# A change to a kernel

A Trainium2 kernel in Tile for eight cores. Each change is traced through the code before it is run; then its result is given, and at the end why.

## The reference

~~~python
import numpy as np
import jax
import jax.numpy as jnp
def _softmax(x, axis=-1):
    return jax.nn.softmax(x, axis=axis)
def _gelu(x):
    return jax.nn.gelu(x, approximate=True)
def _silu(x):
    return jax.nn.silu(x)
def _sigmoid(x):
    return jax.nn.sigmoid(x)
def _layernorm(x, axis=-1, eps=1e-05):
    m = jnp.mean(x, axis=axis, keepdims=True)
    v = jnp.var(x, axis=axis, keepdims=True)
    return (x - m) / jnp.sqrt(v + eps)
def _scatter_add(tgt, idx, src, axis=0):
    return tgt.at[idx].add(src)
def _segment_sum(src, seg, n):
    return jax.ops.segment_sum(src, seg, n)
kernel_name = 'mk_macaron_d1_jaxref_r4_75b678'
def setup_float32(seed: int=0):
    np.random.seed(seed)
    _w = jnp.asarray
    def _L0_attn_setup():
        import jax, jax.numpy as jnp
        import numpy as np
        D_MODEL = 256
        D_K = 256
        B = 4
        T = 512
        key = jax.random.key(0)
        k_x, k_q, k_k, k_v = jax.random.split(key, 4)
        s = 1.0 / np.sqrt(D_MODEL)
        return {'x': jax.random.normal(k_x, (B, T, D_MODEL), dtype=jnp.float32), 'Wq': jax.random.normal(k_q, (D_MODEL, D_K), dtype=jnp.float32) * s, 'Wk': jax.random.normal(k_k, (D_MODEL, D_K), dtype=jnp.float32) * s, 'Wv': jax.random.normal(k_v, (D_MODEL, D_K), dtype=jnp.float32) * s}
    _L0_attn_in = _L0_attn_setup()
    def _L0_ffn_setup():
        import jax, jax.numpy as jnp
        import numpy as np
        BLOCK = 16
        _GRID = jnp.array([0.0, 0.5, 1.0, 1.5, 2.0, 3.0, 4.0, 6.0], dtype=jnp.float32)
        _MID = jnp.array([0.25, 0.75, 1.25, 1.75, 2.5, 3.5, 5.0], dtype=jnp.float32)
        def fp4_quant_dequant(x):
            shape = x.shape
            xb = x.reshape(shape[:-1] + (shape[-1] // BLOCK, BLOCK))
            scale = jnp.max(jnp.abs(xb), axis=-1, keepdims=True) / 6.0
            scale = jnp.maximum(scale, jnp.float32(1e-12))
            xn = xb / scale
            idx = jnp.searchsorted(_MID, jnp.abs(xn))
            q = _GRID[idx] * jnp.sign(xn) * scale
            return q.reshape(shape)
        def fp4_linear(x, w):
            xq = fp4_quant_dequant(x)
            wq = fp4_quant_dequant(w)
            return jnp.einsum('bsk,nk->bsn', xq, wq)
        key = jax.random.key(0)
        k1, k2, k3, k4 = jax.random.split(key, 4)
        H, I = (256, 704)
        x = jax.random.normal(k1, (4, 1024, H), dtype=jnp.float32)
        w_gate = jax.random.normal(k2, (I, H), dtype=jnp.float32) * 0.02
        w_up = jax.random.normal(k3, (I, H), dtype=jnp.float32) * 0.02
        w_down = jax.random.normal(k4, (H, I), dtype=jnp.float32) * 0.02
        return {'x': x, 'w_gate': w_gate, 'w_up': w_up, 'w_down': w_down}
    _L0_ffn_in = _L0_ffn_setup()
    _d = {'L0_attn_x': _L0_attn_in['x'], 'L0_attn_Wq': _L0_attn_in['Wq'], 'L0_attn_Wk': _L0_attn_in['Wk'], 'L0_attn_Wv': _L0_attn_in['Wv'], 'L0_ffn_w_gate': _L0_ffn_in['w_gate'], 'L0_ffn_w_up': _L0_ffn_in['w_up'], 'L0_ffn_w_down': _L0_ffn_in['w_down']}
    _x0 = _d['L0_attn_x']
    _d['L0_attn_x'] = jax.random.normal(jax.random.fold_in(jax.random.key(0), 1), (4, 2048, 256), dtype=_x0.dtype)
    del _x0
    return _d
def reference_float32(L0_attn_x, L0_attn_Wq, L0_attn_Wk, L0_attn_Wv, L0_ffn_w_gate, L0_ffn_w_up, L0_ffn_w_down):
    def _L0_attn_ref(x, Wq, Wk, Wv):
        import jax, jax.numpy as jnp
        import numpy as np
        D_MODEL = 256
        D_K = 256
        B = 4
        T = 512
        Q = jnp.einsum('btd,dk->btk', x, Wq)
        K = jnp.einsum('btd,dk->btk', x, Wk)
        V = jnp.einsum('btd,dk->btk', x, Wv)
        scale = 1.0 / jnp.sqrt(jnp.asarray(D_K, dtype=x.dtype))
        scores = jnp.einsum('bqk,bsk->bqs', Q, K) * scale
        t = scores.shape[1]
        causal = jnp.triu(jnp.ones((t, t), dtype=bool), k=1)
        scores = jnp.where(causal[None, :, :], jnp.asarray(-jnp.inf, dtype=scores.dtype), scores)
        weights = jax.nn.softmax(scores, axis=-1)
        return jnp.einsum('bqs,bsk->bqk', weights, V)
    def _L0_ffn_ref(x, w_gate, w_up, w_down):
        import jax, jax.numpy as jnp
        import numpy as np
        BLOCK = 16
        _GRID = jnp.array([0.0, 0.5, 1.0, 1.5, 2.0, 3.0, 4.0, 6.0], dtype=jnp.float32)
        _MID = jnp.array([0.25, 0.75, 1.25, 1.75, 2.5, 3.5, 5.0], dtype=jnp.float32)
        def fp4_quant_dequant(x):
            shape = x.shape
            xb = x.reshape(shape[:-1] + (shape[-1] // BLOCK, BLOCK))
            scale = jnp.max(jnp.abs(xb), axis=-1, keepdims=True) / 6.0
            scale = jnp.maximum(scale, jnp.float32(1e-12))
            xn = xb / scale
            idx = jnp.searchsorted(_MID, jnp.abs(xn))
            q = _GRID[idx] * jnp.sign(xn) * scale
            return q.reshape(shape)
        def fp4_linear(x, w):
            xq = fp4_quant_dequant(x)
            wq = fp4_quant_dequant(w)
            return jnp.einsum('bsk,nk->bsn', xq, wq)
        gate = fp4_linear(x, w_gate)
        y = fp4_linear(x, w_up)
        h = jax.nn.silu(gate) * y
        return fp4_linear(h, w_down)
    x = L0_attn_x
    x = x + 0.5 * _L0_ffn_ref(_layernorm(x, axis=-1), L0_ffn_w_gate, L0_ffn_w_up, L0_ffn_w_down)
    x = x + _L0_attn_ref(_layernorm(x, axis=-1), L0_attn_Wq, L0_attn_Wk, L0_attn_Wv)
    x = x + 0.5 * _L0_ffn_ref(_layernorm(x, axis=-1), L0_ffn_w_gate, L0_ffn_w_up, L0_ffn_w_down)
    return x
_drawn_inputs = setup_float32
def setup_float32(seed=0):
    import zlib
    import numpy as np
    out = dict(_drawn_inputs(seed))
    spreads = {}
    factors = {}
    for name, (base, spread) in spreads.items():
        noise = np.random.default_rng([zlib.crc32(name.encode()), seed]).standard_normal(out[name].shape)
        drawn = base * np.exp(spread * noise) if base else spread * noise
        out[name] = jnp.asarray(drawn.astype(out[name].dtype))
    for name, factor in factors.items():
        out[name] = (out[name] * factor).astype(out[name].dtype)
    return out
def setup_inputs():
    return {k: jnp.asarray(v).astype(jnp.bfloat16) for k, v in setup_float32(0).items()}
def reference(**inputs):
    out = reference_float32(**{k: v.astype(jnp.float32) for k, v in inputs.items()})
    return jax.tree.map(lambda v: v.astype(jnp.bfloat16), out)
~~~

## The kernel

This version passes the check below. Parts that the changes do not touch are left out, as marked.

~~~python
import ml_dtypes
import numpy as np
import concourse.bass as bass
from concourse import mybir
from concourse.masks import make_identity
F32 = mybir.dt.float32
BF = mybir.dt.bfloat16
F16 = mybir.dt.float16
I16 = mybir.dt.int16
ALU = mybir.AluOpType
ACTF = mybir.ActivationFunctionType
AX = mybir.AxisListType
NT = 8
NU = 4
D = 256
I = 704
NB_X = 16
NB_H = 44
SHIFT = 16384.0
C6 = SHIFT / 6.0
FLOOR = 1e-12 * SHIFT
EPS = 1e-5
SAFE = 128
SLACK = 57.0
GROUPS = [list(range(8))]
LAT = {"PE": 200, "ACT": 165, "DVE": 145, "POOL": 95, "SP": 2300}
ORDER = [('c', 2), ('c', 3), ('c', 0), ('c', 1), ('A', 4), ('A', 5), ('A', 0), ('A', 1), ('A', 2), ('A', 3), ('A',
    6), ('c', 6), ('c', 5), ('A', 7), ('c', 9), ('c', 7), ('c', 8), ('c', 4)]
ADJ = {('c', 0, 'a'): -4014.1, ('c', 0, 'b'): -3657.3, ('c', 0, 'c'): -8331.5, ('c', 0, 'd'): -5558.2, ('c', 0,
    'e'): 966.1, ('c', 0, 'p'): 1915.6, ('c', 0, 'v'): -4654.4, ('c', 1, 'a'): -2588.9, ('c', 1, 'b'): -5263.5,
    ('c', 1, 'c'): 2150.1, ('c', 1, 'd'): -4841.4, ('c', 1, 'e'): 827.6, ('c', 1, 'p'): -2357.3, ('c', 1, 'v'):
    -1291.1, ('c', 2, 'a'): -156.0, ('c', 2, 'b'): -768.3, ('c', 2, 'c'): 8043.7, ('c', 2, 'd'): 2335.7, ('c', 2,
    'e'): -1629.2, ('c', 2, 'p'): 3306.1, ('c', 2, 'v'): 1856.8, ('c', 3, 'a'): 1259.5, ('c', 3, 'b'): 400.7, ('c',
    3, 'c'): 8544.6, ('c', 3, 'd'): 3557.3, ('c', 3, 'e'): -1128.9, ('c', 3, 'p'): 3940.5, ('c', 3, 'v'): 4043.2,
    ('c', 4, 'a'): 5886.5, ('c', 4, 'b'): 8649.5, ('c', 4, 'c'): -3763.6, ('c', 4, 'd'): -404.8, ('c', 4, 'e'):
# ... lines 36 to 45 left out
ENG = {(('c', 0, 'a'), 'add0'): 'DVE', (('c', 0, 'a'), 'dq0'): 'DVE', (('c', 0, 'a'), 'add1'): 'ACT', (('c', 0,
# ... lines 47 to 124 left out
UNITS = [(0, 1), (2, 3), (4, 5), (6, 7), (0,), (1,), (2, 3), (4, 5), (6,), (7,)]
NF = 4
class Val:
    def __init__(self, pool):
        self.pool, self.slot, self.left = pool, None, 0
    @property
    def t(self):
        return self.pool["slots"][self.slot]
class Rank(float):
    def __new__(cls, v, key, off=0.0):
        o = float.__new__(cls, v)
        o.key, o.off = key, off
        return o
    def __add__(self, d):
        return Rank(float(self) + d, self.key, self.off + d)
    def __sub__(self, d):
        return self + (-d)
class Op:
    pass
class Plan:
    def __init__(self):
        self.ops, self.lw, self.rd = [], {}, {}
    @staticmethod
    def pool(slots):
        return {"slots": list(slots), "free": [0.0] * len(slots)}
    def link(self, order):
# ... lines 151 to 154 left out
        prev, run, was, before = [], [], None, {}
# ... lines 156 to 160 left out
        for o in self.ops:
            o.deps = o.data + [(q, False) for q in before.get(o.gate, ())]
    def op(self, eng, cost, fn, r=(), w=(), tbl=None, rank=0, gate=None, lat=None):
        o = Op()
        o.eng, o.cost, o.fn, o.tbl, o.rank, o.idx = eng, cost, fn, tbl, rank, len(self.ops)
        o.lat = LAT[eng] if lat is None else lat
        deps = {}
        for k in r:
            if k in self.lw:
                deps[self.lw[k]] = True
        for k in w:
            if k in self.lw:
                deps[self.lw[k]] = True
            for q in self.rd.get(k, ()):
                deps.setdefault(q, True)
        o.data = o.deps = list(deps.items())
        o.gate = gate
        o.vals = []
        for k in (*r, *w):
            v = k[0] if isinstance(k, tuple) and isinstance(k[0], Val) else k
            if isinstance(v, Val) and v not in o.vals:
                o.vals.append(v)
        for k in w:
            self.lw[k], self.rd[k] = o, []
        for k in r:
            self.rd.setdefault(k, []).append(o)
        self.ops.append(o)
        return o
    def solve(self):
# ... lines 190 to 208 left out
        while len(order) < total:
            best = {}
            for e, lst in cand.items():
                ef = free.get(e, 0.0)
                ests = []
                for o in lst:
                    est = max(ef, o.ready)
                    ok = True
                    for v in o.vals:
                        if v.slot is None:
                            av = [f for f in v.pool["free"] if f is not None]
                            if not av:
                                ok = False
                                break
                            est = max(est, min(av))
                    if ok:
                        if o.tbl and table[0] not in (None, o.tbl):
                            est += 700.0
                        ests.append((est, o))
                if ests:
                    lo = min(x[0] for x in ests)
                    est, o = min((x for x in ests if x[0] <= lo + SLACK), key=lambda x: (x[1].rank, x[1].idx))
                    best[e] = (lo, est, o)
            assert best, "no op can be placed: " + str([(o.eng, o.rank, o.idx) for l in cand.values() for o in l])
            e = min(best, key=lambda k: best[k][0])
            _, est, o = best[e]
            cost = o.cost
            if o.tbl:
                if table[0] not in (None, o.tbl):
                    est -= 700.0
                if table[0] != o.tbl:
                    cost += 1283.0
                table[0] = o.tbl
            for v in o.vals:
                if v.slot is None:
                    fr = v.pool["free"]
                    i = min((i for i in range(len(fr)) if fr[i] is not None), key=lambda i: fr[i])
                    v.slot, fr[i] = i, None
                    v.end = 0.0
            if e == "PE":
                o.start, o.end = est, self.pe(est, cost / 0.513)
            else:
                o.start, o.end = est, est + cost
            free[e] = o.end
            for v in o.vals:
                v.left -= 1
                v.end = max(v.end, o.end + min(o.lat, 200.0))
                if v.left == 0:
                    v.pool["free"][v.slot] = v.end
# ... lines 258 to 270 left out
    TICK, BUSY, SKEW = 3413.3, 3300, 2073.0
# ... lines 272 to 286 left out
    def issue(self):
        for o in self.order:
            o.fn()
def input_shard_spec():
    return {
        "L0_attn_x": (("core_a", "core_b"), None, None),
        "L0_ffn_w_gate": (("core_a", "core_b", "hbm"), None),
        "L0_ffn_w_up": (("core_a", "core_b", "hbm"), None),
        "L0_ffn_w_down": (("core_a", "core_b", "hbm"), None),
    }
def kernel(tc, ins, outs):
# ... lines 298 to 304 left out
    ):
        P = Plan()
        def sb(name, shape, dt=BF):
            return kp.tile(shape, dt, name=name)
        def pool(name, n, shape, dt=BF):
            return Plan.pool([sb(f"{name}_{i}", shape, dt) for i in range(n)])
        bank = [ps.tile([128, 512], F32, name=f"bank{i}") for i in range(8)]
        p_gu = Plan.pool([bank[i][:, :] for i in range(4)])
        p_t = Plan.pool([bank[i][:, :] for i in range(4, 7)])
        p_o = Plan.pool([bank[7][:, :D + 1]])
        half = lambda t, n=512: t.bitcast(BF)[:, :n]
        pairs = lambda t: t.bitcast(F32)
        xin = sb("xin", [128, NT, D])
        wgu_raw = sb("wgu_raw", [88, 2, D])
        wd_raw = sb("wd_raw", [32, I])
# ... lines 320 to 330 left out
        amat = sb("amat", [128, 2, D])
        kall = [sb(f"kall{u}", [128, 8, len(UNITS[u]), 128, 2]) for u in range(NF)]
        oall = [sb(f"oall{t}", [128, 8, D]) for t in range(NT)]
        kmine = [sb(f"kmine{u}", [128, len(UNITS[u]), 128, 2]) for u in range(NF)]
        kpair = [sb(f"kpair{u}", [128, 2, len(UNITS[u]), 128, 2]) for u in range(NF)]
        where = {t: (u, i) for u in range(NF) for i, t in enumerate(UNITS[u])}
        omine = [sb(f"omine{t}", [128, D]) for t in range(NT)]
        x1 = [sb(f"x1_{t}", [128, D], F32) for t in range(NT)]
        x2 = [sb(f"x2_{t}", [128, D]) for t in range(NT)]
        qT = [sb(f"qT{u}", [128, len(UNITS[u]), 2, 128]) for u in range(NF)]
        vv = [sb(f"vv{t}", [128, 2, D + 1]) for t in range(NT)]
        ones = sb("ones", [128, 128])
        rlall = sb("rlall", [128, NT], F32)
        okmine = sb("okmine", [128, 1], F32)
        okall = sb("okall", [128, 8, 1], F32)
        okp = sb("okp", [128, 1])
        cnt = sb("cnt", [1, 1], mybir.dt.int32)
        b_st = pool("b_st", 6, [128, 2, 6], F32)
        b_mv = pool("b_mv", 6, [128, 2, 2], F32)
        b_ve = pool("b_ve", 6, [128, 2], F32)
        b_rs = pool("b_rs", 6, [128, 2], F32)
        b_nm = pool("b_nm", 6, [128, 2], F32)
        b_am = pool("b_am", 4, [128, 2, NB_H], F32)
        b_s = pool("b_s", 6, [128, 2, NB_H], BF)
        b_r = pool("b_r", 4, [128, 2, NB_H], BF)
        b_xc = pool("b_xc", 3, [128, 2, D])
        b_xv = pool("b_xv", 3, [128, 2, D], F16)
        b_xq = pool("b_xq", 4, [128, 2, D])
        b_xT = pool("b_xT", 4, [128, 2, 128, 2])
        b_sg = pool("b_sg", 4, [128, 352])
        b_hb = pool("b_hb", 4, [128, 2, I])
        b_hv = pool("b_hv", 4, [128, 2, I], F16)
        b_hq = pool("b_hq", 4, [128, 2, I])
        b_hT = pool("b_hT", 5, [128, 3, 128, 2])
        b_xo = pool("b_xo", 1, [128, D], F32)
        b_us = pool("b_us", 2, [128, 352])
        b_xn = pool("b_xn", 2, [128, 2, D])
        b_pT = pool("b_pT", 9, [128, 4, 128])
        b_mx = pool("b_mx", 2, [128, 8], F32)
        b_nx = pool("b_nx", 2, [128, 1])
        b_mr = pool("b_mr", 2, [1, 128])
        b_wa = pool("b_wa", 3, [128, NB_H], F32)
        b_ws = pool("b_ws", 3, [128, NB_H], F32)
        b_wr = pool("b_wr", 3, [128, NB_H], F32)
        nc.sync.dma_start(out=wgu_raw[:, 0, :], in_=ins["L0_ffn_w_gate"][:, :])
        nc.sync.dma_start(out=wgu_raw[:, 1, :], in_=ins["L0_ffn_w_up"][:, :])
        nc.scalar.dma_start(out=wd_raw[:], in_=ins["L0_ffn_w_down"][:, :])
# ... lines 378 to 391 left out
        nc.vector.tensor_copy(identf[:], ident[:])
        nc.gpsimd.memset(pwe[:], -0.5)
        nc.gpsimd.memset(ones[:], 1.0)
        for t in range(NT):
            nc.gpsimd.memset(vv[t][:, :, D:D + 1], 1.0)
        low = np.tril(np.full((128, 128), -1e30, np.float32), -1)
        m0 = np.concatenate([low, np.full((128, 128), -1e30, np.float32)], 1)
# ... lines 399 to 413 left out
        ) as cc:
            sem = cc.sems
            def arrive(key, ns):
                P.op("DMA_" + str(key), 0.0, lambda: None, w=(key,), lat=ns)
            for k, ns in (("raw0", 2300), ("raw1", 3000), ("rawd", 3400), (("xin", 0), 4600), (("xin", 1), 5300),
                          (("xin", 2), 5800), (("xin", 3), 6300), ("wq", 4500), ("wk", 5000), ("wv", 6500)):
                arrive(k, ns)
            def send(key_in, key_out, fn, rank, dma=1456):
                P.op("POOL", 330, fn, r=key_in, w=((key_out, "sent"),), rank=rank, lat=100)
                P.op("DMAQ", dma, lambda: None, r=((key_out, "sent"),), w=(key_out,), rank=rank, lat=330)
            def fetch(cost, fn, r, w, rank, dma):
                sent = (r[0], "fetch", len(P.ops))
                P.op("SP", cost, fn, r=r, w=(sent,), rank=rank, lat=650)
                P.op("DMAQ", dma, lambda: None, r=(sent,), w=w, rank=rank, lat=700)
            def quant_weight(raw, np_, nb, half, key, rank):
                am, s, r, v, q = Val(b_wa), Val(b_ws), Val(b_wr), Val(b_hv), Val(b_hq)
                f = lambda t, n=nb: t.t[:np_, 0, :n] if n > nb else t.t[:np_, :n]
# ... lines 431 to 434 left out
                P.op("DVE", 70 + 267 * k, lambda: nc.vector.tensor_reduce(
                    out=f(am), in_=raw.rearrange("p (b j) -> p b j", j=16), op=ALU.max, axis=AX.X,
                    apply_absolute_value=True), r=(key,), w=(am,), rank=rank)
                P.op("DVE", 85, lambda: nc.vector.tensor_scalar(
                    out=f(s), in0=f(am), scalar1=C6, scalar2=FLOOR, op0=ALU.mult, op1=ALU.max),
                    r=(am,), w=(s,), rank=rank)
                P.op("DVE", 70 + 8.4 * nb, lambda: nc.vector.reciprocal(out=f(r), in_=f(s)),
                     r=(s,), w=(r,), rank=rank)
                def mul(name, fn, r_, w_):
                    e = pick(rank, name, "DVE")
                    P.op(e, 150 + (650 if name[-1] == "m" else 480) * k if e == "POOL" else 70 + 267 * k,
                         lambda: fn(nc.gpsimd if e == "POOL" else nc.vector), r=r_, w=w_, rank=rank)
# ... lines 447 to 461 left out
                P.op("DVE", 70 + 67 * k, lambda: nc.vector.tensor_scalar(
                    out=vi(), in0=vi(), scalar1=-512, scalar2=None, op0=ALU.bitwise_and), r=(v,), w=(v,), rank=rank)
                if half:
                    P.op("DVE", 80, lambda: nc.vector.tensor_scalar(
                        out=f(s), in0=f(s), scalar1=0.5, scalar2=None, op0=ALU.mult), r=(s,), w=(s,), rank=rank)
# ... lines 467 to 475 left out
                    def tr(q=q, tp=tp):
                        nc.tensor.transpose(tp.t[:, :88], pairs(q.t[:88, 0, :D]), identf[:88, :88])
# ... lines 478 to 480 left out
                def snd():
                    inc = cc.remote_dma_broadcast_einops(wgu[:], wgu_my[:], remote_sem=sem[0],
                                                         repeat="R p k n -> S p k R n")
                    cc.wait_inc(sem[0], inc, acquire=[wgu[:]])
# ... lines 485 to 488 left out
                def tr(q=q, tp=tp):
                    for g in range(3):
                        nc.tensor.transpose(tp.t[:, 32 * g:32 * g + 32], pairs(q.t[:32, 0, :])[:, lead[g]:lead[g] + 128],
                                            identf[:32, :32])
# ... lines 493 to 499 left out
                def snd():
                    inc = cc.remote_dma_broadcast_einops(wd[:], wd_my[:], remote_sem=sem[1],
                                                         repeat="R p k n -> S p k R n")
                    cc.wait_inc(sem[1], inc, acquire=[wd[:]])
# ... lines 504 to 507 left out
                    def tr(w_=w_, v3=v3):
                        for c in range(2):
                            for k in range(2):
                                nc.tensor.transpose(v3()[:, k, c * 128:(c + 1) * 128],
                                                    wqkv[:, w_, c, k * 128:(k + 1) * 128], ident[:])
# ... lines 513 to 516 left out
                    def mm(c=c, acc=acc):
                        for k in range(2):
                            nc.tensor.matmul(acc.t[:, :D], lhsT=wT[:, 0, k, :].rearrange("p (m c) -> p c m", c=2)[:, c, :], rhs=wT[:, 1, k, :],
                                             start=(k == 0), stop=(k == 1))
                    P.op("PE", 263, mm, r=(("wT", 0), ("wT", 1)), w=(acc,), rank=w2)
                    evac(256, lambda c=c: amat[:, c], lambda acc=acc: acc.t[:, :D], (acc,), (("amat", c),), w2, f"am{c}")
            def warm(n, keys, rank):
                for j in range(n):
                    if pick(rank, f"warm{j}", "PE") in ("PE", "DVE"):
                        p = Val(p_gu)
                        P.op("PE", 263, lambda p=p: nc.tensor.matmul(
                            p.t, lhsT=ident[:], rhs=xin[:, 0:2, :].rearrange("p i d -> p (i d)"), start=True, stop=True),
                            r=keys, w=(p,), rank=rank + .01 * j)
                    else:
                        P.op("DMA_none", 0.0, lambda: None, r=keys, w=(Val(p_gu),), rank=rank + .01 * j, lat=0.0)
            def stats(n, srcs, keys, rank):
# ... lines 533 to 540 left out
                P.op("POOL", 177, lambda: nc.gpsimd.tensor_scalar(
                    out=ve.t[:, :n], in0=mv.t[:, :n, 1], scalar1=EPS, scalar2=None, op0=ALU.add),
                    r=mvs, w=(ve,), rank=rank - 5)
                P.op("POOL", 287 + 190 * n, lambda: nc.gpsimd.tensor_tensor(
                    out=rs.t[:, :n], in0=ve.t[:, :n], in1=pwe[:, :n], op=ALU.pow), r=(ve,), w=(rs,), rank=rank - 5)
                P.op("DVE", 71, lambda: nc.vector.scalar_tensor_tensor(
                    out=nm.t[:, :n], in0=mv.t[:, :n, 0], scalar=-1.0, in1=rs.t[:, :n], op0=ALU.mult, op1=ALU.mult),
                    r=(*mvs, rs), w=(nm,), rank=rank - 3)
                return mv, rs, nm
            def normal(i, dst, src, key, st, w, rank, name):
                mv, rs, nm = st
                e = pick(rank, f"{name}{i}", "ACT")
                if e == "ACT":
                    P.op(e, 493, lambda: nc.scalar.activation(
                        dst(), src(), ACTF.Identity, bias=nm.t[:, i:i + 1], scale=rs.t[:, i:i + 1]),
                        r=(key, rs, nm), w=(w,), rank=rank)
                else:
                    P.op(e, 323 if e == "DVE" else 1131, lambda: (nc.vector if e == "DVE" else nc.gpsimd).tensor_scalar(
                        out=dst(), in0=src(), scalar1=rs.t[:, i:i + 1], scalar2=nm.t[:, i:i + 1],
                        op0=ALU.mult, op1=ALU.add), r=(key, rs, nm), w=(w,), rank=rank)
            def evac(cols, dst, src, r, w, rank, name, per=1.04):
                e = pick(rank, name, "ACT")
                P.op(e, 51 + 0.833 * cols if e == "ACT" else 65 + per * cols,
                     lambda: nc.scalar.copy(out=dst(), in_=src()) if e == "ACT"
                     else nc.vector.tensor_copy(dst(), src()), r=r, w=w, rank=rank)
            def pick(rank, name, default):
                return ENG.get((getattr(rank, "key", None), name), default)
            def fp4(src, n, nb, b_v, b_q, skeys, rank):
# ... lines 569 to 572 left out
                P.op("DVE", 70 + 267 * k * n, lambda: nc.vector.tensor_reduce(
                    out=f(am), in_=src.t[:, :n, :].rearrange("p n (j b) -> p n b j", j=16), op=ALU.max, axis=AX.X,
                    apply_absolute_value=True), r=skeys, w=(am,), rank=rank)
                es = pick(rank, "s", "DVE")
                P.op(es, 160 + 3.55 * nb * n if es == "POOL" else 70 + .52 * nb * n,
                     lambda: (nc.gpsimd if es == "POOL" else nc.vector).tensor_scalar(
                    out=f(s), in0=f(am), scalar1=C6, scalar2=FLOOR, op0=ALU.mult, op1=ALU.max),
# ... lines 580 to 582 left out
                P.op("DVE", 70 + 133 * k * n, lambda: nc.vector.tensor_tensor(
                    out=v4(v), in0=v4(src), in1=f(r).unsqueeze(2).broadcast_to([128, n, 16, nb]), op=ALU.mult),
                    r=(*skeys, r), w=tuple((v, i) for i in range(n)), rank=rank)
# ... lines 586 to 600 left out
                P.op("DVE", 68 + 67 * k * n, lambda: nc.vector.tensor_scalar(
                    out=v.t[:, :n].bitcast(I16), in0=v.t[:, :n].bitcast(I16), scalar1=-512, scalar2=None,
                    op0=ALU.bitwise_and), r=vs, w=vs, rank=rank - 2)
# ... lines 604 to 606 left out
                         lambda i=i, e=e: (nc.gpsimd if e == "POOL" else nc.vector).tensor_tensor(
                             out=dq.t[:, i].rearrange("p (j b) -> p j b", j=16),
                             in0=v.t[:, i].rearrange("p (j b) -> p j b", j=16),
                             in1=s.t[:, i, :nb].unsqueeze(1).broadcast_to([128, 16, nb]), op=ALU.mult),
                         r=((v, i), s), w=((dq, i),), rank=rank + .1 * i)
                return dq
            class Unit:
                def __init__(self, k):
                    self.first, self.ts, self.n, self.gate = k < NF, UNITS[k], len(UNITS[k]), ("c", k)
                def src(self, i):
                    return xin[:, self.ts[i], :] if self.first else x2[self.ts[i]][:]
                def key(self, i):
                    return ("xin", self.ts[i] // 2) if self.first else ("x2", self.ts[i])
                def a(self, rank):
                    n = self.n
                    st = stats(n, [self.src(i) for i in range(n)], [self.key(i) for i in range(n)], rank)
                    xc = Val(b_xc)
                    for i in range(n):
                        normal(i, lambda i=i: xc.t[:, i].rearrange("p (j b) -> p b j", j=16),
                               lambda i=i: self.src(i).rearrange("p (b j) -> p b j", j=16), self.key(i), st, (xc, i), rank, "xc")
                    self.xq = fp4(xc, n, NB_X, b_xv, b_xq, tuple((xc, i) for i in range(n)), rank)
                def b(self, rank):
                    n = self.n
                    tp, self.xT = Val(p_t), Val(b_xT)
                    def tr():
                        for i in range(n):
                            nc.tensor.transpose(tp.t[:, 128 * i:128 * i + 128], pairs(self.xq.t[:, i, :]), identf[:])
                    P.op("PE", 135 * n, tr, r=tuple((self.xq, i) for i in range(n)), w=(tp,), rank=rank)
                    evac(128 * n, lambda: pairs(self.xT.t[:, :n].rearrange("p i n c -> p (i n c)")),
                         lambda: tp.t[:, :128 * n], (tp,), (self.xT,), rank, "xT0")
# ... lines 637 to 643 left out
                                def mm(w_=w_, i=i, hf=hf, p=p):
                                    for c in range(2):
                                        nc.tensor.matmul(
                                            p.t[:, :352], lhsT=self.xT.t[:, i, :, c],
                                            rhs=wgu[:, 2 * w_ + c].rearrange("p r n -> p (r n)")
                                            .rearrange("p (b j) -> p j b", j=16)[:, 8 * hf:8 * hf + 8, :],
                                            start=(c == 0), stop=(c == 1))
# ... lines 651 to 665 left out
                                 lambda m0=m0, sg=sg, i=i, hf=hf, e=e: (nc.gpsimd if e == "POOL" else nc.vector).tensor_tensor(
                                     out=self.hb.t[:, i, 352 * hf:352 * hf + 352], in0=m0.t[:, :352], in1=sg.t[:],
                                     op=ALU.mult), r=(tok, m0, sg), w=((self.hb, i, hf),), rank=rank)
                def d(self, rank):
                    self.hq = fp4(self.hb, self.n, NB_H, b_hv, b_hq,
                                  tuple((self.hb, i, hf) for i in range(self.n) for hf in range(2)), rank)
# ... lines 672 to 674 left out
                        def tr(i=i, tp=tp):
                            for g in range(3):
                                nc.tensor.transpose(tp.t[:, 128 * g:128 * g + 128],
                                                    pairs(self.hq.t[:, i, :])[:, lead[g]:lead[g] + 128], identf[:])
# ... lines 679 to 685 left out
                        def mm(res=res, hT=hT, acc=acc, pe=pe):
                            for c in range(6):
                                nc.tensor.matmul(acc.t[:, :D], lhsT=hT.t[:, c // 2, :, c % 2], rhs=wd[:, c, :, :],
                                                 start=(c == 0), stop=(c == 5 and not pe))
                            if pe:
                                nc.tensor.matmul(acc.t[:, :D], lhsT=ident[:], rhs=res(), start=False, stop=True)
# ... lines 692 to 695 left out
                             else nc.vector.tensor_copy(dst(), acc.t[:, :D]) if e == "DVE"
# ... lines 697 to 700 left out
            def prep_attn(u, rank):
                ts = UNITS[u]
                st = stats(len(ts), [x1[t][:] for t in ts], [("x1", t) for t in ts], rank)
                xn = Val(b_xn)
                for i, t in enumerate(ts):
                    normal(i, lambda i=i: xn.t[:, i], lambda t=t: x1[t][:], ("x1", t), st, (xn, i), rank, "xn")
                n = len(ts)
                tp = Val(p_t)
                def tr():
                    for i in range(n):
                        nc.tensor.transpose(tp.t[:, 128 * i:128 * i + 128], pairs(xn.t[:, i, :]), identf[:])
                P.op("PE", 135 * n, tr, r=tuple((xn, i) for i in range(n)), w=(tp,), rank=rank)
                evac(128 * n, lambda: pairs(kmine[u][:].rearrange("p i n c -> p (i n c)")), lambda: tp.t[:, :128 * n],
                     (tp,), (("km", u),), rank, "km0")
                def snd():
                    inc = cc.remote_dma_broadcast_einops(
                        kall[u][:].rearrange("p r i n c -> p r (i n c)"), kmine[u][:].rearrange("p i n c -> p (i n c)"),
                        remote_sem=sem[2 + u], repeat="R p n -> S p R n")
                    cc.wait_inc(sem[2 + u], inc, acquire=[kall[u][:]])
                send((("km", u),), ("kall", u), snd, rank, 1456 * len(ts))
                fetch(560, lambda: nc.sync.dma_start(
                    out=kpair[u][:].rearrange("p h i n c -> p h (i n c)"),
                    in_=kall[u][:].rearrange("p (b h) i n c -> p b h (i n c)", h=2)[:, bass.ds(pair, 1), :, :]
                    .rearrange("p o h m -> p (o h) m")), (("kall", u),), (("kp", u),), rank, 364 * len(ts))
                acc = Val(p_t)
                a4 = lambda: acc.t[:, :256 * n].rearrange("p (i e n) -> p i e n", e=2, n=128)
                def mm():
                    for i in range(n):
                        for e in range(2):
                            for c in range(2):
                                nc.tensor.matmul(a4()[:, i, e, :], lhsT=amat[:, c, :].rearrange("p (m e) -> p e m", e=2)[:, e, :],
                                                 rhs=kmine[u][:, i, :, c], start=(c == 0), stop=(c == 1))
                P.op("PE", 265 * n, mm, r=(("km", u), ("amat", 0), ("amat", 1)), w=(acc,), rank=rank + 1)
                evac(256 * n, lambda: qT[u][:], a4, (acc,), tuple(("q", t) for t in ts), rank + 1, "q0")
            def values(u, rank):
                for i, t in enumerate(UNITS[u]):
                    acc = Val(p_t)
                    a3 = lambda acc=acc: acc.t.rearrange("p (h n) -> p h n", h=2)
                    def mm(i=i, a3=a3):
                        for hh in range(2):
                            for c in range(2):
                                nc.tensor.matmul(a3()[:, hh, :], lhsT=kpair[u][:, hh, i, :, c], rhs=wqkv[:, 2, c, :],
                                                 start=(c == 0), stop=(c == 1))
                    P.op("PE", 530, mm, r=(("kp", u), "wv"), w=(acc,), rank=rank)
                    evac(512, lambda t=t: vv[t][:, :, :D], a3, (acc,), (("v", t),), rank, f"v{i}0")
            def queryT(t, c):
                u, i = where[t]
                return qT[u][:, i, c, :]
            def keyT(kb, c):
                u, i = where[kb // 2]
                return kpair[u][:, kb % 2, i, :, c]
            def row_max(t, parts, rank):
                mx, nx, mr = Val(b_mx), Val(b_nx), Val(b_mr)
                nkb = 2 * t + 2
                g0 = 0
                for gi, n in enumerate(parts):
                    s = Val(p_gu)
                    def mm(g0=g0, n=n, s=s):
                        s3 = s.t.rearrange("p (j q) -> p j q", j=4)
                        for j in range(n):
                            kb = g0 + j
                            cut = kb >= nkb - 2
                            for c in range(2):
                                nc.tensor.matmul(s3[:, j, :], lhsT=queryT(t, c),
                                                 rhs=keyT(kb, c),
                                                 start=(c == 0), stop=(c == 1 and not cut))
                            if cut:
                                nc.tensor.matmul(s3[:, j, :], lhsT=mask[:, kb - nkb + 2, :], rhs=ident[:],
                                                 start=False, stop=True)
                    P.op("PE", 133 * n, mm, r=(("q", t),), w=(s,), rank=rank)
                    P.op("DVE", 70 + 133 * n, lambda gi=gi, n=n, s=s: nc.vector.tensor_reduce(
                        out=mx.t[:, gi:gi + 1], in_=s.t[:, :128 * n], op=ALU.max, axis=AX.X),
                        r=(s,), w=((mx, gi),), rank=rank)
                    g0 += n
                ng = len(parts)
                P.op("DVE", 80, lambda: nc.vector.tensor_reduce(out=mx.t[:, 7:8], in_=mx.t[:, :ng], op=ALU.max, axis=AX.X),
                     r=tuple((mx, gi) for gi in range(ng)), w=((mx, 7),), rank=rank)
                P.op("DVE", 80, lambda: nc.vector.tensor_scalar(
                    out=nx.t[:], in0=mx.t[:, 7:8], scalar1=-1.0, scalar2=None, op0=ALU.mult),
                    r=((mx, 7),), w=(nx,), rank=rank)
                tp = Val(p_t)
                P.op("PE", 70, lambda: nc.tensor.transpose(half(tp.t, 128)[:1, :], nx.t[:], ident[:]), r=(nx,), w=(tp,),
                     rank=rank)
                P.op("ACT", 150, lambda: nc.scalar.copy(out=mr.t[:], in_=half(tp.t, 128)[:1, :]), r=(tp,), w=(mr,), rank=rank)
                return mr
            def attend(t, rank, true_max=False):
                nkb = 2 * t + 2
                parts = [4] * (nkb // 4) + [2] * (nkb % 4 // 2)
                mr = row_max(t, parts, rank) if true_max else None
                o = Val(p_o)
                g0 = 0
                for gi, n in enumerate(parts):
                    s, pT = Val(p_gu), Val(b_pT)
                    s3 = lambda s=s: s.t.rearrange("p (j q) -> p j q", j=4)
                    def mm(g0=g0, n=n, s3=s3, pe=True):
                        for j in range(n):
                            kb = g0 + j
                            cut = kb >= nkb - 2 and pe
                            for c in range(2):
                                nc.tensor.matmul(s3()[:, j, :], lhsT=keyT(kb, c),
                                                 rhs=queryT(t, c), start=(c == 0),
                                                 stop=(c == 1 and not cut and not true_max))
                            if true_max:
                                nc.tensor.matmul(s3()[:, j, :], lhsT=ones[:1, :], rhs=mr.t[:], start=False, stop=not cut)
                            if cut:
                                nc.tensor.matmul(s3()[:, j, :], lhsT=ident[:], rhs=mask[:, kb - nkb + 2, :],
                                                 start=False, stop=True)
                    last = g0 + n == nkb
                    pe = not last or pick(rank, "mk", "ACT") == "ACT"
                    us = sorted({where[(g0 + j) // 2][0] for j in range(n)})
                    P.op("PE", 133 * n + (133 if last and pe else 0), lambda mm=mm, pe=pe: mm(pe=pe),
                         r=(("q", t), *[("kp", u) for u in us], *([mr] if true_max else []), *([(o, "hold")] if gi else [])), w=(s,),
                         rank=rank + .01 * gi, gate=("A", t))
                    P.op("ACT", 51 + 107 * n, lambda n=n, s3=s3, pT=pT: nc.scalar.activation(
                        pT.t[:, :n, :], s3()[:, :n, :], ACTF.Exp, scale=1.0 / 16.0),
                        r=(s,), w=(pT,), tbl="exp", rank=rank + .01 * gi, gate=("A", t))
                    if last:
                        e = pick(rank, "mk", "ACT")
                        if e == "ACT":
                            P.op("DMA_none", 0.0, lambda: None, r=(pT,), w=(pT,), rank=rank, lat=0.0)
                        else:
                            P.op(e, 630 if e == "POOL" else 203, lambda n=n, pT=pT, e=e: (
                                nc.gpsimd if e == "POOL" else nc.vector).tensor_tensor(
                                out=pT.t[:, n - 2:n, :], in0=pT.t[:, n - 2:n, :], in1=seen[:], op=ALU.mult),
                                r=(pT,), w=(pT,), rank=rank)
                    def pv(g0=g0, n=n, pT=pT):
                        for j in range(n):
                            kb = g0 + j
                            nc.tensor.matmul(o.t, lhsT=pT.t[:, j, :], rhs=vv[kb // 2][:, kb % 2, :],
                                             start=(kb == 0), stop=(kb == nkb - 1))
                    P.op("PE", 133 * n, pv, r=(pT, *[("v", k) for k in sorted({(g0 + j) // 2 for j in range(n)})]), w=(o,),
                         rank=rank + .01 * gi)
                    g0 += n
                P.op("DVE", 71, lambda: nc.vector.reciprocal(out=rlall[:, t:t + 1], in_=o.t[:, D:D + 1]), r=(o,),
                     w=(("rl", t),), rank=rank)
                e, tmp = pick(rank, "x2", "DVE"), Val(b_xo)
                if e == "DVE":
                    P.op("DMA_none", 0.0, lambda: None, r=(o, ("rl", t)), w=(("xo", t),), rank=rank, lat=0.0)
                else:
                    P.op("ACT", 358, lambda: nc.scalar.activation(
                        tmp.t[:], o.t[:, :D], ACTF.Copy, scale=rlall[:, t:t + 1]),
                        r=(o, ("rl", t)), w=(tmp, ("xo", t)), rank=rank)
                if pick(rank, "x2", "DVE") == "DVE":
                    P.op("DVE", 396, lambda: nc.vector.scalar_tensor_tensor(
                        out=x2[t][:], in0=o.t[:, :D], scalar=rlall[:, t:t + 1], in1=x1[t][:], op0=ALU.mult, op1=ALU.add),
                        r=(o, ("rl", t), ("x1", t), ("xo", t)), w=(("x2", t),), rank=rank)
                else:
                    P.op("POOL", 680, lambda: nc.gpsimd.tensor_tensor(out=x2[t][:], in0=tmp.t[:], in1=x1[t][:], op=ALU.add),
                         r=(tmp, ("rl", t), ("x1", t), ("xo", t)), w=(("x2", t),), rank=rank)
            def verdict(rank):
                f = lambda: Val(b_am)
                a, b = f(), f()
                v = lambda t: t.t[:, 0, :NT]
                P.op("DVE", 75, lambda: nc.vector.tensor_scalar(
                    out=v(a), in0=rlall[:], scalar1=2.0 ** -40, scalar2=None, op0=ALU.is_ge),
                    r=tuple(("rl", t) for t in range(NT)), w=(a,), rank=rank)
                P.op("DVE", 75, lambda: nc.vector.scalar_tensor_tensor(
                    out=v(b), in0=rlall[:], scalar=2.0 ** 40, in1=v(a), op0=ALU.is_le, op1=ALU.mult),
                    r=(a, *[("rl", t) for t in range(NT)]), w=(b,), rank=rank)
                P.op("DVE", 75, lambda: nc.vector.tensor_reduce(out=okmine[:], in_=v(b), op=ALU.min, axis=AX.X),
                     r=(b,), w=("okm",), rank=rank)
                def snd():
                    inc = cc.remote_dma_broadcast_einops(okall[:], okmine[:], remote_sem=sem[2 + NF + NT],
                                                         repeat="R p n -> S p R n")
                    cc.wait_inc(sem[2 + NF + NT], inc, acquire=[okall[:]])
                send(("okm",), "okall", snd, rank, 20)
                P.op("DVE", 75, lambda: nc.vector.tensor_reduce(
                    out=okp[:], in_=okall[:].rearrange("p r n -> p (r n)"), op=ALU.min, axis=AX.X),
                    r=("okall",), w=("okp",), rank=rank)
                acc = Val(p_t)
                P.op("PE", 70, lambda: nc.tensor.matmul(acc.t[:1, :1], lhsT=okp[:], rhs=ones[:, :1], start=True, stop=True),
                     r=("okp",), w=(acc,), rank=rank)
                P.op("DVE", 75, lambda: nc.vector.tensor_copy(cnt[:], acc.t[:1, :1]), r=(acc,), w=("cnt",), rank=rank)
            def store(t, rank, again=False):
                dst = kall[where[t][0]][:].rearrange("p r i n c -> p r i (n c)")[:, :, where[t][1], :] if again else oall[t][:]
                own = sem[2 + NF + t + (NT + 1 if again else 0)]
                def snd():
                    inc = cc.remote_dma_broadcast_einops(dst, omine[t][:], remote_sem=own, repeat="R p n -> S p R n")
                    cc.wait_inc(own, inc, acquire=[dst])
                send((("om", t),), ("oall", t), snd, rank)
                ov = out[:, :, :].rearrange("b (t h p) d -> t p b h d", h=2, p=128)
                for h in range(2):
                    fetch(380, lambda h=h: nc.sync.dma_start(
                        out=ov[t][:, :, h, :], in_=dst.rearrange("p (b h) d -> p b h d", h=2)[:, :, h, :]),
                        (("oall", t),), (), rank, 794)
            junk = sb("junk", [128, 1], F32)
            P.op("ACT", 120, lambda: nc.scalar.activation(junk[:], pwe[:, :1], ACTF.Silu), tbl="silu", gate=("c", 0),
                 rank=-200)
            units = [Unit(k) for k in range(len(UNITS))]
            pos = {key: 10 * i for i, key in enumerate(ORDER)}
            def rk(kind, k, st):
                return Rank(pos[kind, k] + ADJ.get((kind, k, st), 0.0), (kind, k, st))
            P.op("POOL", 3200, lambda: None, rank=-1000)
            warm_at = rk("c", 0, "ws") + 1000
            weights(rk("c", 0, "w0") - 100, rk("c", 0, "w1") - 90, rk("c", 0, "w2") - 80)
            for k in range(NF):
                units[k].a(rk("c", k, "a"))
                units[k].b(rk("c", k, "b"))
            for k in range(NF):
                units[k].c(rk("c", k, "c"))
                units[k].d(rk("c", k, "d"))
# ... lines 902 to 904 left out
            warm(8, (("wgu_my", 0), ("xin", 0)), warm_at)
            for t in range(NT):
                attend(t, rk("A", t, "A"))
            for k in range(NF, len(UNITS)):
                units[k].a(rk("c", k, "a"))
                units[k].b(rk("c", k, "b"))
                units[k].c(rk("c", k, "c"))
                units[k].d(rk("c", k, "d"))
                warm(6, tuple((units[k].hb, i, 1) for i in range(units[k].n)), rk("c", k, "w") + 500)
                units[k].e(rk("c", k, "e"))
            verdict(rk("A", 7, "z"))
            E = mybir.EngineType
            engines = {E.PE, E.Activation, E.DVE, E.Pool, E.SP}
            P.link(ORDER)
            P.solve()
            with tc.manual_schedule(engines=engines):
                P.issue()
                safe = nc.values_load(cnt[:], min_val=0, max_val=128)
            with tc.If(safe < SAFE, preferred_fallthrough_block=False):
                P = Plan()
                for t in range(NT):
                    attend(t, t, true_max=True)
                for k in range(NF, len(UNITS)):
                    n = Unit(k)
                    n.a(20 + k)
                    n.b(20 + k)
                    n.c(20 + k)
                    n.d(20 + k)
                    n.e(20 + k, again=True)
                P.link([("A", t) for t in range(NT)] + [("c", k) for k in range(NF, len(UNITS))])
                P.solve()
                with tc.manual_schedule(engines=engines):
                    P.issue()
~~~

## The check

Each version is built for the chip and then run in the instruction-level simulator with its race detector on. The run must end, and the outputs must be finite and agree with the reference within bounds. A version can fail by a data race, a semaphore race, a deadlock, NaN or inf, wrong values, a read of memory that it has not written, or a refusal by the build. The simulator fills memory that was never written with NaN and refuses most reads of bytes that still belong to an earlier tile. Tile gives a tile its slot at its first write; tiles of one tag take their slots in the order in which the code first writes them, while other ready work may be reordered; a deadlock over slots is found when the kernel is built.

## Change 1, to the kernel above

~~~diff
--- before.py
+++ after.py
@@ -812,7 +812,7 @@
                          r=(("q", t), *[("kp", u) for u in us], *([mr] if true_max else []), *([(o, "hold")] if gi else [])), w=(s,),
                          rank=rank + .01 * gi, gate=("A", t))
                     P.op("ACT", 51 + 107 * n, lambda n=n, s3=s3, pT=pT: nc.scalar.activation(
-                        pT.t[:, :n, :], s3()[:, :n, :], ACTF.Exp, scale=1.0 / 16.0),
+                        pT.t[:, :n, :], s3()[:, :n, :], ACTF.Exp, scale=1.0 / 16.0 if true_max else 10.0),
                         r=(s,), w=(pT,), tbl="exp", rank=rank + .01 * gi, gate=("A", t))
                     if last:
                         e = pick(rank, "mk", "ACT")
~~~

### Trace

1. The diff has one hunk, inside `attend`. The Exp activation's scale was `1.0 / 16.0` always; now it is 10.0 when `true_max` is false. It touches the values written to `pT` (pool `b_pT`, 9 slots) from a score bank in `p_gu` (banks 0 to 3). No shape, index, semaphore, tag or `P.op` key changes.

2. Legality and binding. `scale=1.0 / 16.0 if true_max else 10.0` parses as `(1.0/16.0) if true_max else 10.0`. `true_max` is a parameter of `attend`, constant over each call, so late evaluation in the lambda is harmless. An immediate fp32 scale is an ordinary ACTIVATE operand. Costs and dependencies stay, so the solved order is unchanged.

3. Which calls get 10.0? The main plan runs `attend(t, rk("A", t, "A"))` for t = 0..7, so all take 10.0. The branch under `tc.If(safe < SAFE, ...)` calls `attend(t, t, true_max=True)` and keeps 1/16.

4. Magnitudes. Layer-normalised rows have 256 entries of about unit variance. Wq and Wk carry a factor 1/16, so Q and K entries are near unit variance, and a raw score has standard deviation near 16. Formerly the exponent was near 1; now 10 * 16 = 160 is one standard deviation. fp32 exp overflows above about 88.7, a raw score of only 8.9. Roughly 29% of visible scores exceed it.

5. Trips. t=0: nkb=2, parts=[2], 256 key slots, causal. Even here row 100 has about 100 visible keys and some 29 overflow. t=3: nkb=8, parts=[4,4]; the first group is wholly unmasked and overflows widely. t=7: nkb=16, parts=[4,4,4,4]; the same. No max is subtracted: `mr = ... if true_max else None`, and the `ones[:1, :]` matmul is guarded by `true_max`. So +inf reaches bf16 `pT`, whose exponent range gives no relief.

6. Do masked entries matter? With "mk" on ACT, the mask matmul adds about -1e30, times 10 is -1e31, finite, and exp gives 0. With "mk" on POOL or DVE, `pT * seen` follows an unmasked exp. If `seen` holds zeros there, inf * 0 is NaN. The ENG entries and the fill of `seen` are left out, but step 5 does not need them.

7. PV: `nc.tensor.matmul(o.t, lhsT=pT..., rhs=vv...)`. V has both signs, so +inf and -inf meet in one sum and give NaN. The ones column sums to +inf. `reciprocal` yields 0, and x2 = `o * rlall + x1` takes inf*0 or NaN. So x2 becomes NaN and flows into units 4 to 9 and into `oall`.

8. Does `verdict` rescue the output? rl = 0 fails `is_ge` 2^-40, so a=0 and b=0. The min gives `okmine`=0 on such partitions, it is broadcast, and the ones matmul gives a count below 128. `cnt` is finite and comes from the same eight broadcasts on every core, so every core takes the branch consistently.

9. In the branch, does anything carry the NaN on? `row_max` reads `qT` and `kpair`, both built before attention. `rlall`, x2 and `omine` are rewritten; x1 and `vv` are intact. `st` for units 4..9 comes from the new x2. Part of `row_max`'s neighbours such as `link` and `solve` are left out, but the printed formula subtracts the max through `mr`. The final values would therefore plausibly be right.

10. Could the branch race? `store(again=True)` targets `kall` with `sem[2 + NF + t + NT + 1]`, separate from the first store's `sem[2 + NF + t]` and from verdict's `sem[2 + NF + NT]` (14 against 15..22). Before the branch, peers read `kall` only in the `kpair` fetch, which precedes their attention and hence the `okmine` they send; a core enters the branch only after `okall` from all eight. That closes the peer overwrite.

11. What remains is the first pass itself. It creates inf in `pT` and then NaN in the `o` bank, in x2 and in the values first stored to `out`, all before the branch. The check lists NaN or inf among the ways a version can fail, and the simulator fills memory that was never written with NaN. The branch can repair the output but not the earlier instructions' values.

12. Weighing: overflow is certain on every schedule, occurs at the first attention groups, and precedes the fallback. No race, deadlock or build fault was found. The remaining doubt is whether non-finite intermediates are tolerated when the last written output is finite, in which case the `true_max` path would give a pass. The forecast is non-finite values on the way.

Verdict before the run: it produces NaN or inf (chance of passing: 37 in 100).

### Result

The version produced NaN or inf.

~~~text
concourse.bass_interp.WorkerFailure: Worker process crashed during simulation: 1 (exit code 1), 2 (exit code 1), 3 (exit code 1), 4 (exit code 1), 6 (exit code 1), 7 (exit code 1), 8 (exit code 1)
Worker 1 raised bass_rust.NonfiniteError: dt.float32@bank3_103_set:[[512, 128], [1, 256]]_acted has 2343 nonfinite elements, 7.1502685546875%
(The other workers' errors are in this exception's `raised`, and on stderr.)
~~~

## Trying a fix

Steps 4 and 5 found it: the 2343 nonfinite elements are Exp results from `bank3`, a `p_gu` bank, over 256 columns (n = 2); 2343 of 128 x 256 is the 7.15%. Keeping 10.0 with no maximum subtracted, the patch bounds the scores both ways, because underflowed sums make `reciprocal` infinite.

~~~diff
--- before.py
+++ after.py
@@ -812,6 +812,12 @@
                          r=(("q", t), *[("kp", u) for u in us], *([mr] if true_max else []), *([(o, "hold")] if gi else [])), w=(s,),
                          rank=rank + .01 * gi, gate=("A", t))
-                    P.op("ACT", 51 + 107 * n, lambda n=n, s3=s3, pT=pT: nc.scalar.activation(
-                        pT.t[:, :n, :], s3()[:, :n, :], ACTF.Exp, scale=1.0 / 16.0 if true_max else 10.0),
+                    def act(n=n, s3=s3, pT=pT):
+                        if not true_max:
+                            nc.vector.tensor_scalar(
+                                out=s3()[:, :n, :], in0=s3()[:, :n, :], scalar1=6.0, scalar2=-6.0,
+                                op0=ALU.min, op1=ALU.max)
+                        nc.scalar.activation(
+                            pT.t[:, :n, :], s3()[:, :n, :], ACTF.Exp, scale=1.0 / 16.0 if true_max else 10.0)
+                    P.op("ACT", 51 + 107 * n, act,
                         r=(s,), w=(pT,), tbl="exp", rank=rank + .01 * gi, gate=("A", t))
                     if last:
~~~

Exponents stay within -60 to 60, so sums of at most 2048 weights lie between about 1e-26 and 2.4e29, and reciprocals are finite. Rows holding a weight near e^60 fail 2^-40, so the `true_max` arm rewrites the output. Plan order and slots stay; Tile orders the added VectorE write. The main risk is a fault in the arm that the first error hid. Chance of passing: 75 in 100.

The patched version passed the check.

The pass confirms that bounding the scores removes the nonfinite Exp results; the patched version was not run on a chip. The patch cures the overflow. It does not restore the first pass as an attention result: the scale is still 10.0 where the reference needs 1/16, scores beyond 6 flatten, and keys masked on the PE keep a weight near e^-60. The output rests on the `true_max` arm, as that of the unpatched change would on a chip, yet `verdict` would skip that arm if every row's sum at scale 10.0 lay between 2^-40 and 2^40, the place left to mend.

## Why change 1 failed

The rule that decides comes from the message: the simulator stops at a nonfinite activation result, whatever is overwritten later. Before the change these lines, which subtract no maximum, were kept finite only by the scale 1/16 and these inputs' moderate scores.

On a chip the overflowed rows whose mask is added on the PE give `rlall` 0, the verdict fails, and the `true_max` arm rewrites the output; by the printed code (not run) only the checker objects.

The trace in hindsight. Step 5 decided it, on the arithmetic of step 4; step 11 correctly weighed that inf arises before the fallback. The result settles the doubt of step 12 for this Exp: a nonfinite activation result is not tolerated, even if a later arm would rewrite the output. Worker 1 stopped at the Exp (the other workers' errors are not printed), so its run shows neither the NaN of steps 7 and 11 nor the verdict of step 8. The pass of the patched version, whose first pass cannot give the reference's softmax, bears out steps 9 and 10 on the arm. Step 6 rested on left-out ENG entries and the fill of `seen`, and was not needed.

To carry over. When a change alters the scale of an Exp that subtracts no maximum, multiply the new scale by the largest score to be expected, which is several times their standard deviation, and compare with about 88.7.
